# A change to a kernel

A Trainium2 kernel in raw Bass. Each change is traced through the code before it is run; then its result is given, and at the end why.

## The inputs

From the reference program:

~~~python
kernel_name = 'mk_vit_tower_d1_tok_img1024_r4_acc035'
~~~

The reference program's inputs, by name, type and shape:

~~~text
x: float32 [64, 3, 96, 96]
L0_tok_W1: float32 [768, 256]
L0_tok_b1: float32 [256]
L0_tok_W2: float32 [256, 256]
L0_tok_b2: float32 [256]
L0_attn_q_w: float32 [256, 256]
L0_attn_q_b: float32 [256]
L0_attn_k_w: float32 [256, 256]
L0_attn_k_b: float32 [256]
L0_attn_v_w: float32 [256, 256]
L0_attn_v_b: float32 [256]
L0_attn_o_w: float32 [256, 256]
L0_attn_o_b: float32 [256]
L0_ffn_task_ids: int32 [4]
L0_ffn_gw1: float32 [256, 512]
L0_ffn_gb1: float32 [512]
L0_ffn_gw2: float32 [512, 8]
L0_ffn_gb2: float32 [8]
L0_ffn_We1: float32 [8, 256, 512]
L0_ffn_be1: float32 [8, 512]
L0_ffn_We2: float32 [8, 512, 256]
L0_ffn_be2: float32 [8, 256]
L0_ffn_Ws1: float32 [256, 512]
L0_ffn_bs1: float32 [512]
L0_ffn_Ws2: float32 [512, 256]
L0_ffn_bs2: float32 [256]
~~~

## The kernel

This version passes the check below. Parts that the changes do not touch are left out, as marked.

~~~python
import concourse.bass as bass
from concourse import mybir
from contextlib import ExitStack
F32 = mybir.dt.float32
BF16 = mybir.dt.bfloat16
I32 = mybir.dt.int32
U32 = mybir.dt.uint32
ALU = mybir.AluOpType
ACT = mybir.ActivationFunctionType
AX = mybir.AxisListType
ds = bass.ds
P = 128
IMAGES, SEQ = 64, 36
D = 256
CD = D // P
KP = 768 // P
H, DH = 16, 16
HC = H // CD
HID = 512
CH = HID // P
E = 8
T = IMAGES * SEQ
NG = 3 * SEQ
GROUPS = -(-IMAGES // 3)
NL = T - (GROUPS - 1) * NG
ROW = D + 1 + E
REGION = T + P
DUMMY = E * REGION
TILES = 2 * T // P + E - 1
EPS = 1e-5
QUART = 4
C_ID = 0
C_MASK = C_ID + P
C_HEAD = C_MASK + NG
C_TRI = C_HEAD + HC
C_IOTA = C_TRI + P
C_BASE = C_IOTA + E
C_LT = C_BASE + E
C_J = C_LT + E * E
C_TOK = C_J + TILES * E
C_PADT = C_TOK + GROUPS
C_VALID = C_PADT + 1
C_N = C_VALID + 1
CHOOSE = 5
ROUTE = 16
PAIRS = GROUPS // 2
SENDS = 4
BLOCK = 32
VSTEP = DH + BLOCK
class Group:
    def __init__(self, turns, turn, r, count):
        self.turns, self.turn, self.r = turns, turn, r
        self.g = turn * turns + r
        self.par = r % 2
        known = isinstance(self.g, int)
        self.exists = not known or 0 <= self.g < count
        self.n = NL if known and self.g == GROUPS - 1 else NG
        self.n2 = NG + NL if known and self.g == PAIRS - 1 else 2 * NG
    def group(self, i):
        return Group(2, self.g, i, GROUPS)
    def is_number(self, g):
        return isinstance(self.g, int) and self.g == g
    def use(self, slots):
        return self.turn * (self.turns // slots) + self.r // slots + 1
def wait(engine, semaphore, value):
    if isinstance(value, int) and value <= 0:
        return
    engine.wait_ge(semaphore, value)
def wait_alone(engine, semaphore, value):
    if isinstance(value, int) and value <= 0:
        return
    engine.wait_ge(semaphore, value)
    if not isinstance(value, int):
        engine.nop(nofuse=True)
def pipeline(engine, step, depth, count=GROUPS, turns=2):
    start = -(-(depth + 2) // turns) * turns
    stop = (count - 1) // turns * turns
    def run(turn, u):
        step(lambda s: Group(turns, turn + (u - s) // turns, (u - s) % turns, count))
    for t in range(start):
        run(t // turns, t % turns)
    with engine.Fori(start // turns, stop // turns) as turn:
        for u in range(turns):
            run(turn, u)
    for t in range(stop, count + depth):
        run(t // turns, t % turns)
def head_at(i):
    c, s, b = i // HC, i // QUART % 2, i % QUART
    return c * HC + 2 * b + s
def spread(ap, shape):
    return ap.unsqueeze(1).broadcast_to(shape)
def spread_in(ap, shape):
    return ap.unsqueeze(2).broadcast_to(shape)
def vit_kernel(nc, a):
    ctx = ExitStack()
    with ctx:
        def sb(name, shape, dt=F32):
            return ctx.enter_context(nc.sbuf_tensor(name, shape, dt))
        def sem(name):
            return ctx.enter_context(nc.semaphore(name))
# ... lines 101 to 109 left out
        wv = wattn[:, CD * 2 * D:CD * 3 * D].rearrange("p (k n) -> p k n", k=CD)
# ... lines 111 to 144 left out
        def pair(*shape):
            return [piece(*shape), piece(*shape)]
# ... lines 147 to 150 left out
        q_t = pair(CD, NG)
# ... lines 152 to 160 left out
        xn_t = sb("xn_t", [P, CD, NG])
        k_t = sb("k_t", [P, CD, NG])
# ... lines 163 to 165 left out
        rsum_t = sb("rsum_t", [P, CD, NG])
# ... lines 167 to 182 left out
        before = [batch(E) for i in range(2)]
# ... lines 184 to 204 left out
        def late(*shape):
            n = shape[0] * (shape[1] if len(shape) > 1 else 1)
            v = routed[:, left[0]:left[0] + n]
            left[0] += n
            assert left[0] <= GROUPS * ROW
            return v if len(shape) == 1 else v.rearrange("p (c n) -> p c n", c=shape[0])
# ... lines 211 to 219 left out
        bank = [ctx.enter_context(nc.psum_tensor(f"bank{i}", [P, 512], F32)) for i in range(8)]
        def view(b, c, n):
            return bank[b][:, 0:c * NG].rearrange("p (c n) -> p c n", n=NG)[:, :, 0:n]
        S = {name: sem(name) for name in """
# ... lines 224 to 237 left out
        def _(sp):
            def load(dst, src, s, n=16):
                sp.dma_start(dst, src).then_inc(S[s], 16)
            load(w1, a["w1"], "w1_in")
            def load_patch(i):
                wait(sp, S["emb_done"], i * CD)
                src = a["patch"][ds(i * P, P), :]
                sp.dma_start(patch, src.rearrange("p (k n) -> p k n", k=KP)).then_inc(S["patch_in"], 16)
            load_patch(0)
            load(cols[:], a["cols"], "cols_in")
            load(const[:], a["const"], "const_in")
            load(w2, a["w2"], "w2_in")
            load(rows[:], a["rows"].broadcast_to([P, 4 * D]), "rows_in")
            load(wqk, a["wqk"], "wqk_in")
            load(wv, a["wv"], "wv_in")
            load(wo, a["wo"], "wo_in")
            load_patch(1)
            with sp.Fori(2, PAIRS) as i:
                load_patch(i)
            load(gw1[:], a["gw1"], "gw1_in")
            load(gw2[:], a["gw2"], "gw2_in")
            load(ws1[:], a["ws1"], "ws1_in")
            load(ws2[:], a["ws2"], "ws2_in")
            load(we1[:], a["we1"], "we1_in")
            sp.wait_ge(S["pv_done"], GROUPS)
            sp.wait_ge(S["rt_done"], GROUPS)
            load(we2, a["we2"], "late_in")
            sp.wait_ge(S["pad_set"], 1)
            sp.dma_start(a["slots"][DUMMY:DUMMY + P, :], pad[:]).then_inc(S["pads_in"], 16)
            sp.dma_start(a["acc"][T:T + P, :], pad[:, 0:D]).then_inc(S["acc_in"], 16)
            sp.wait_ge(S["tabled"], 1)
            for e in range(E):
                c = sp.value_load(count_i[0:1, e:e + 1], min_val=0, max_val=T)
                sp.dma_start(a["slots"][ds(c + e * REGION, P), :], pad[:]).then_inc(S["pads_in"], 16)
            sp.wait_ge(S["tabled"], 1)
            sp.wait_ge(S["sent_ready"], 1)
            load(be1r, a["be1"].broadcast_to([P, E * HID]), "late_in")
            load(be2r, a["be2"].broadcast_to([P, E * D]), "late_in")
            sp.wait_ge(S["pads_in"], 16 * (E + 1))
            for i in range(SENDS):
                sp.wait_ge(S[f"scatter{i}"], 16 * 2 * len(range(i, GROUPS, SENDS)))
            def tile_load(j, u):
                r = sp.value_load(table[0:1, ds(j, 1)], min_val=0, max_val=DUMMY)
                wait(sp, S["xet_done"], j - 3)
                wait(sp, S["meta_done"], j - 3)
                sp.dma_start(xe[u], a["slots"][ds(r, P), :]).then_inc(S[f"xe{u}_in"], 16)
            for j in range(4):
                tile_load(j, j)
            with sp.Fori(1, TILES // 4) as q:
                for u in range(4):
                    tile_load(q * 4 + u, u)
            for j in range(TILES // 4 * 4, TILES):
                tile_load(j, j % 4)
            sp.wait_ge(S["added"], 16 * TILES)
        @block.tensor
        def _(pe):
            mm = nc.tensor.matmul
            def embed(i, m, ks=range(KP)):
                pe.wait_ge(S["patch_in"], 16 * (i + 1))
                for k in ks:
                    last = mm(bank[3 - m][:, 0:2 * NG], w1[:, k, m * P:(m + 1) * P], patch[:, k, :],
                              start=k == 0, stop=k == KP - 1)
                if k == KP - 1:
                    last.then_inc(S["emb_done"], 1)
            def embed_ahead(G, ks):
                if G.exists and (not isinstance(G.turn, int) or G.turn + 1 < PAIRS):
                    wait(pe, S["probt_ready"], G.g * 4)
                    embed(G.turn + 1, G.r, ks)
            def token(G):
                n = G.n
                if G.is_number(0):
                    pe.wait_ge(S["w2_in"], 16)
                    pe.wait_ge(S["prep_dve"], 1)
                pe.wait_ge(S["silu_done"], G.turn + 1)
                wait(pe, S["v_ready"], G.g)
                for c in range(CD):
                    last = mm(bank[5][0:n, 0:D], silu[:, c, G.r * NG:G.r * NG + n], w2[:, c, :], start=c == 0, stop=c == CD - 1)
                last.then_inc(S["tok_done"], 1)
            def norm1_t(G):
                n = G.n
                if G.is_number(0):
                    pe.wait_ge(S["const_in"], 16)
                pe.wait_ge(S["ln1_done"], G.g + 1)
                wait(pe, S["rt_ready"], G.g - 1)
                for c in range(CD):
                    last = nc.tensor.transpose(bank[4][:, c * NG:c * NG + n], xn[0:n, c * P:(c + 1) * P],
                                               ident[0:n, 0:n])
                last.then_inc(S["t1_done"], 1)
            def project_qk(b, first, n):
                for c in range(CD):
                    m = first + c
                    for k in range(CD):
                        last = mm(bank[b][:, c * NG:c * NG + n], wqk[:, k, m * P:(m + 1) * P], xn_t[:, k, 0:n],
                                  start=k == 0, stop=k == CD - 1)
                last.then_inc(S["qk_done"], 1)
            def qkv(new, mid):
                G = new
                n = G.n
                if G.is_number(0):
                    for s in "wqk_in wv_in".split():
                        pe.wait_ge(S[s], 16)
                pe.wait_ge(S["xnt_ready"], G.g + 1)
                wait(pe, S["k_ready"], G.g)
                wait(pe, S["xn2t_ready"], G.g - 1)
                project_qk(6, CD, n)
                if mid.exists:
                    sums_t(mid)
                for k in range(CD):
                    last = mm(bank[5][0:n, 0:D], xn_t[:, k, 0:n], wv[:, k, :], start=k == 0, stop=k == CD - 1)
                last.then_inc(S["v_done"], 1)
                wait(pe, S["probt_ready"], G.g * 4)
                project_qk(0, 0, n)
            def scores(G):
                n = G.n
                pe.wait_ge(S["q_ready"], G.g + 1)
                for j in range(H // QUART):
                    pe.wait_ge(S["km_ready"], G.g * CD + j * QUART // HC + 1)
                    if j == 2:
                        pe.wait_ge(S["pre_done"], min(G.g + 3, CD * PAIRS) if isinstance(G.g, int) else G.g + 3)
                    wait(pe, S["probt_ready"], (G.g - 1) * 4 + j + 1)
                    o = view(j, QUART, n)[0:n]
                    c = j * QUART // HC
                    mm(o, q_t[G.par][:, c, 0:n], km[G.par][:, j * QUART:(j + 1) * QUART, 0:n], start=True,
                       stop=True).then_inc(S["score_done"], 1)
            def probs_t(G, j):
                n = G.n
                pe.wait_ge(S["exp_done"], G.g * 4 + j + 1)
                for i in range(QUART):
                    last = nc.tensor.transpose(bank[j][0:n, i * NG:i * NG + n], prob[0:n, j * QUART + i, 0:n],
                                               ident[0:n, 0:n])
                last.then_inc(S["pt_done"], 1)
            def values(G, j):
                n = G.n
                pe.wait_ge(S["v_ready"], G.g + 1)
                wait(pe, S["attt_ready"], G.g)
                c = j * QUART // HC
                pe.wait_ge(S["probt_ready"], G.g * 4 + j + 1)
                for b in range(QUART):
                    h, second = head_at(j * QUART + b), j % 2
                    at = DH + h * VSTEP - DH * second
                    last = mm(bank[7][b * BLOCK:(b + 1) * BLOCK, c * NG:c * NG + n],
                              v_wide[G.par][0:n, at:at + BLOCK], prob_t[0:n, j * QUART + b, 0:n],
                              start=not second, stop=bool(second))
                if j == H // QUART - 1:
                    last.then_inc(S["pv_done"], 1)
            def sums_t(G):
                n = G.n
                pe.wait_ge(S["rsum_done"], G.g * 3 + 3)
                nxt = min(G.g + 2, GROUPS) if isinstance(G.g, int) else G.g + 2
                pe.wait_ge(S["xnt_ready"], nxt)
                for c in range(CD):
                    last = nc.tensor.transpose(bank[4][:, (CD + c) * NG:(CD + c) * NG + n],
                                               rsum_w[0:n, c * HC:(c + 1) * HC, :].rearrange("p h d -> p (h d)"),
                                               ident[0:n, 0:n])
                last.then_inc(S["rt_done"], 1)
            def project(G):
                n = G.n
                if G.is_number(0):
                    pe.wait_ge(S["wo_in"], 16)
                pe.wait_ge(S["attt_ready"], G.g + 1)
                nxt = min(G.g + 2, GROUPS) if isinstance(G.g, int) else G.g + 2
                pe.wait_ge(S["k_ready"], nxt)
                wait(pe, S["xn2t_ready"], G.g)
                for c in range(CD):
                    last = mm(bank[6][0:n, 0:D], att_t[:, c, 0:n], wo[:, c, :], start=c == 0, stop=c == CD - 1)
                last.then_inc(S["o_done"], 1)
            def norm2_t(G):
                n = G.n
                pe.wait_ge(S["ln2_done"], G.g + 1)
                for c in range(CD):
                    last = nc.tensor.transpose(bank[6][:, c * NG:c * NG + n], xn2[0:n, c * P:(c + 1) * P],
                                               ident[0:n, 0:n])
                last.then_inc(S["t3_done"], 1)
            def hidden(G, w):
                n = G.n2
                for m in range(CH):
                    at = m % 2 * 2 * NG
                    for k in range(CD):
                        last = mm(bank[2 * G.par + m // 2][:, at:at + n], w[:, k, m * P:(m + 1) * P],
                                  xn2t_all[:, k, ds(G.g * 2 * NG, n)], start=k == 0, stop=k == CD - 1)
                return last
            def route_hidden(G):
                wait(pe, S["gelu_done"], G.g - 1)
                hidden(G, gw1).then_inc(S["gh_done"], 1)
            def start_b(i):
                pe.wait_ge(S["gw1_in"], 16)
                pe.wait_ge(S["xn2t_ready"], 2 * (i + 1))
                pe.wait_ge(S["probt_ready"], 4 * GROUPS)
                route_hidden(Group(2, 0, i, PAIRS))
            def step_a(at):
                new, mid, old = at(0), at(1), at(2)
                if mid.exists:
                    scores(mid)
                if old.exists:
                    project(old)
                if old.is_number(GROUPS - 1):
                    start_b(1)
                if mid.exists:
                    probs_t(mid, 0)
                if new.exists:
                    token(new)
                if mid.exists:
                    probs_t(mid, 1)
                    values(mid, 0)
                    probs_t(mid, 2)
                    values(mid, 1)
                    probs_t(mid, 3)
                    values(mid, 2)
                    values(mid, 3)
                embed_ahead(new, range(0, 2))
                if new.exists:
                    norm1_t(new)
                if old.exists:
                    norm2_t(old)
                embed_ahead(new, range(2, 4))
                if new.exists:
                    qkv(new, mid)
                elif mid.exists:
                    sums_t(mid)
                    start_b(0)
                embed_ahead(new, range(4, KP))
            pe.wait_ge(S["w1_in"], 16)
            for m in range(CD):
                embed(0, m)
            pipeline(pe, step_a, 2)
            def route_logits(G):
                n = G.n2
                pe.wait_ge(S["gelu_done"], G.g + 1)
                wait(pe, S["logit_out"], G.g - 1)
                for c in range(CH):
                    last = mm(bank[4 + G.par][0:E, 0:n], gw2[:, c, :], gh[G.par][:, c, 0:n], start=c == 0,
                              stop=c == CH - 1)
                last.then_inc(S["logit_done"], 1)
# ... lines 471 to 487 left out
            pe.wait_ge(S["xn2t_ready"], GROUPS)
            pe.wait_ge(S["rt_ready"], GROUPS)
            pe.wait_ge(S["attt_ready"], GROUPS)
            pipeline(pe, step_b, 2, PAIRS)
            def rank():
# ... lines 493 to 495 left out
                mm(ranks, ones[0:NG, 0:NG], before[1][0:NG].rearrange("p g e -> p (g e)"), start=False,
                   stop=True).then_inc(S["rank_done"], 1)
                mm(bank[7][0:1, 0:E], ones[0:NG, 0:1], count_all[0:NG, :], start=True, stop=True).then_inc(
                    S["totals_done"], 1)
            def shared_hidden(G):
                wait(pe, S["shgelu_done"], G.g - 1)
                hidden(G, ws1).then_inc(S["sh_done"], 1)
# ... lines 503 to 513 left out
            def step_c(at):
                if at(0).exists:
                    shared_hidden(at(0))
                if at(0).is_number(1):
                    rank()
                if at(1).exists:
                    shared_out(at(1))
            pe.wait_ge(S["ws1_in"], 16)
            pe.wait_ge(S["ws2_in"], 16)
            pe.wait_ge(S["gelu_done"], PAIRS)
            pipeline(pe, step_c, 1, PAIRS)
            pe.wait_ge(S["tabled"], 1)
            pe.wait_ge(S["we1_in"], 16)
            pe.wait_ge(S["late_in"], 48)
            pe.wait_ge(S["shgelu_done"], PAIRS)
            pe.wait_ge(S["acc_ready"], PAIRS)
            def expert_of(G):
                return pe.value_load(table[0:1, ds(G.g + TILES, 1)], min_val=0, max_val=E - 1)
# ... lines 532 to 562 left out
            def step_d(at):
# ... lines 564 to 568 left out
                    down(at(3))
                if at(2).exists:
                    hidden_t(at(2))
            pipeline(pe, step_d, 3, TILES, 4)
        @block.scalar
        def _(act):
            def act_tanh(G):
                wait(act, S["silu_done"], G.turn)
                act.wait_ge(S["pre_done"], (G.turn + 1) * CD)
                nc.scalar.activation(tanh_h[:], pre[:], ACT.Tanh, scale=0.5).then_inc(S["tanh_done"], 1)
            def act_rt(G):
                act.wait_ge(S["rt_done"], G.g + 1)
                nc.scalar.copy(rsum_t[:, :, 0:G.n], view(4, 2 * CD, G.n)[:, CD:, :]).then_inc(S["rt_ready"], 1)
            def act_exp(G, j):
                n = G.n
                act.wait_ge(S["diff_done"], G.g * 4 + j + 1)
                pj = prob[0:n, j * QUART:(j + 1) * QUART, 0:n]
                nc.scalar.activation(pj, pj, ACT.Exp, scale=DH ** -0.5).then_inc(S["exp_done"], 1)
            def act_probt(G, j):
                n = G.n
                act.wait_ge(S["pt_done"], G.g * 4 + j + 1)
                wait(act, S["pv_done"], G.g)
                nc.scalar.copy(prob_t[0:n, j * QUART:(j + 1) * QUART, 0:n], view(j, QUART, n)[0:n]).then_inc(
                    S["probt_ready"], 1)
            def act_xnt(G):
                act.wait_ge(S["t1_done"], G.g + 1)
                nc.scalar.copy(xn_t[:, :, 0:G.n], view(4, CD, G.n)).then_inc(S["xnt_ready"], 1)
            def act_xn2t(G):
                act.wait_ge(S["t3_done"], G.g + 1)
                nc.scalar.copy(xn2t_all[:, :, ds(G.g * NG, G.n)], view(6, CD, G.n)).then_inc(S["xn2t_ready"], 1)
            def act_qk(G, i, dst, b):
                n = G.n
                act.wait_ge(S["qk_done"], G.g * 2 + i + 1)
                for c in range(CD):
                    m = (1 - i) * CD + c
                    last = nc.scalar.activation(dst[:, c, 0:n], bank[b][:, c * NG:c * NG + n], ACT.Identity,
                                                bias=qkbc[:, m:m + 1])
                last.then_inc(S["q_ready" if i else "k_ready"], 1)
            def step_a(at):
                new, mid, old = at(0), at(1), at(2)
                if new.exists and new.r == 0:
                    act_tanh(new)
                if mid.exists:
                    act_exp(mid, 0)
                    act_exp(mid, 1)
                    act_probt(mid, 0)
                    act_exp(mid, 2)
                    act_probt(mid, 1)
                    act_exp(mid, 3)
                    act_probt(mid, 2)
                    act_probt(mid, 3)
                if new.exists:
                    act_xnt(new)
                if old.exists:
                    act_xn2t(old)
                if new.exists:
                    wait(act, S["km_ready"], new.g * CD)
                    act_qk(new, 0, k_t, 6)
                if mid.exists:
                    act_rt(mid)
                if new.exists:
                    act_qk(new, 1, q_t[new.par], 0)
            act.wait_ge(S["cols_in"], 16)
            nc.scalar.activation(warm[:], cols[:, 0:1], ACT.Tanh)
            pipeline(act, step_a, 2)
            def act_gelu(G):
                act.wait_ge(S["gh_done"], G.g + 1)
                wait(act, S["logit_done"], G.g - 1)
                gelu(G, ACT.Gelu, gb1c).then_inc(S["gelu_done"], 1)
            def gelu(G, function, bias):
                n = G.n2
                for m in range(CH):
                    at = m % 2 * 2 * NG
                    last = nc.scalar.activation(gh[G.par][:, m, 0:n], bank[2 * G.par + m // 2][:, at:at + n],
                                                function, bias=bias[:, m:m + 1])
                return last
            def step_b(at):
                if at(0).exists:
                    act_gelu(at(0))
            pipeline(act, step_b, 2, PAIRS)
            act.wait_ge(S["choose"], CHOOSE * GROUPS)
            nc.scalar.activation(num[0:NG], num[0:NG], ACT.Tanh, scale=0.5).then_inc(S["htanh_done"], 1)
            def act_shared(G):
                act.wait_ge(S["sh_done"], G.g + 1)
                act.wait_ge(S["logit_done"], PAIRS)
                wait(act, S["so_done"], G.g - 1)
                gelu(G, ACT.Gelu_apprx_tanh, bs1c).then_inc(S["shgelu_done"], 1)
            def acc_store(G):
                act.wait_ge(S["acc_ready"], G.g + 1)
                if G.n2 == 2 * NG:
                    src = resid[0:NG, ds(G.g * 2 * D, 2 * D)].rearrange("p (i d) -> p i d", i=2)
# ... lines 660 to 666 left out
            def step_c(at):
                if at(0).exists:
                    act_shared(at(0))
                if at(2).exists:
                    acc_store(at(2))
            pipeline(act, step_c, 2, PAIRS)
            def act_rows(G):
                act.wait_ge(S["xet_done"], G.g + 1)
                nc.scalar.copy(xe_t[G.par][:, :, :], bank[G.par][:, 0:D].rearrange("p (c n) -> p c n", c=CD)).then_inc(
                    S["xet_ready"], 1)
            def act_egelu(G):
                act.wait_ge(S["epre_done"], G.g + 1)
                wait(act, S["eht_done"], G.g - 1)
                nc.scalar.activation(ehid[G.par][:, :], epre[:, :], ACT.Gelu_apprx_tanh).then_inc(S["egelu_done"], 1)
            def step_d(at):
                if at(0).exists:
                    act_rows(at(0))
                if at(1).exists:
                    act_egelu(at(1))
            pipeline(act, step_d, 3, TILES, 4)
        @block.vector
        def _(dve):
            V = nc.vector
            dve.wait_ge(S["const_in"], 16)
            dve.wait_ge(S["w2_in"], 16)
            V.tensor_scalar(w2, w2, 0.5, None, ALU.mult)
            V.memset(ones[:], 1.0).then_inc(S["prep_dve"], 1)
            def dve_pre(i, m, done):
                dve.wait_ge(S["emb_done"], done)
                wait(dve, S["silu_done"], i)
                V.tensor_scalar(pre[:, m, :], bank[3 - m][:, 0:2 * NG], b1c[:, m:m + 1], None,
                                ALU.add).then_inc(S["pre_done"], 1)
            def pre_ahead(G):
                if not isinstance(G.turn, int) or G.turn + 1 < PAIRS:
                    dve_pre(G.turn + 1, G.r, G.g + CD + 1)
            def dve_silu(G):
                dve.wait_ge(S["tanh_done"], G.turn + 1)
                wait(dve, S["tok_done"], G.g)
                V.scalar_tensor_tensor(out=silu[:], in0=tanh_h[:], scalar=1.0, in1=pre[:],
                                       op0=ALU.add, op1=ALU.mult).then_inc(S["silu_done"], 1)
            def largest(G, j):
                n = G.n
                pj = prob[0:n, j * QUART:(j + 1) * QUART, 0:n]
                dve.wait_ge(S["score_done"], G.g * 4 + j + 1)
                wait(dve, S["pt_done"], (G.g - 1) * 4 + j + 1)
                wait(dve, S["rsum_done"], (G.g - 1) * 3 + 1)
                mask = spread(const[0:n, C_MASK:C_MASK + n], [n, QUART, n])
                V.tensor_tensor(pj, view(j, QUART, n)[0:n], mask, ALU.add).then_inc(S["mask_done"], 1)
                dve.wait_ge(S["mask_done"], G.g * 4 + j + 1)
                wait(dve, S["diff_done"], (G.g - 1) * 4 + j + 1)
                V.reduce_max(smax[0:n, j * QUART:(j + 1) * QUART], pj, AX.X).then_inc(S["smax_done"], 1)
            def dve_token(G):
                n = G.n
                dve.wait_ge(S["tok_done"], G.g + 1)
                wait(dve, S["base_done"], G.g)
                V.tensor_tensor(tok[0:n, :], bank[5][0:n, 0:D], b2r[0:n, :], ALU.add).then_inc(S["ln1_stat"], 1)
                wait_alone(dve, S["ln1_stat"], G.g * 3 + 1)
                V.bn_stats(stat[0:n, 0, :], tok[0:n, :]).then_inc(S["ln1_stat"], 1)
                wait_alone(dve, S["ln1_stat"], G.g * 3 + 2)
                V.bn_aggr(mv[0:n, 0, :], stat[0:n, 0:1, :]).then_inc(S["ln1_stat"], 1)
            def dve_norm1(G):
                n = G.n
                dve.wait_ge(S["ln1_rstd"], G.g * 2 + 2)
                wait(dve, S["t1_done"], G.g)
                V.tensor_scalar(xn[0:n, :], tok[0:n, :], mv[0:n, 0, 0:1], rstd[0:n, 0, :], ALU.subtract,
                                ALU.mult).then_inc(S["ln1_done"], 1)
            def dve_residual(G):
                n = G.n
                r = resid[0:n, ds(G.g * D, D)]
                dve.wait_ge(S["o_done"], G.g + 1)
                dve.wait_ge(S["base_done"], G.g + 1)
                V.tensor_tensor(r, bank[6][0:n, 0:D], r, ALU.add).then_inc(S["x1_done"], 1)
                wait_alone(dve, S["x1_done"], G.g + 1)
                V.bn_stats(stat[0:n, 1, :], r).then_inc(S["ln2_stat"], 1)
                wait_alone(dve, S["ln2_stat"], G.g * 2 + 1)
                V.bn_aggr(mv[0:n, 1, :], stat[0:n, 1:2, :]).then_inc(S["ln2_stat"], 1)
            def dve_norm2(G):
                n = G.n
                dve.wait_ge(S["ln2_rstd"], G.g * 2 + 2)
                wait(dve, S["t3_done"], G.g)
                wait(dve, S["routed_ready"], G.g)
                V.tensor_scalar(xn2[0:n, :], resid[0:n, ds(G.g * D, D)], mv[0:n, 1, 0:1], rstd[0:n, 1, :],
                                ALU.subtract, ALU.mult).then_inc(S["ln2_done"], 1)
            def dve_sums(G):
                n = G.n
                r = S["rsum_done"]
                dve.wait_ge(S["exp_done"], G.g * 4 + 4)
                for c in range(CD):
                    last = V.reduce_sum(rsum[0:n, c * HC:(c + 1) * HC].rearrange("p (b s) -> p s b", s=2),
                                        prob[0:n, c * HC:(c + 1) * HC, 0:n].rearrange("p (s b) k -> p s b k", s=2),
                                        AX.X)
                last.then_inc(r, 1)
                dve.wait_ge(r, G.g * 3 + 1)
                V.reciprocal(rsum[0:n, :], rsum[0:n, :]).then_inc(r, 1)
                dve.wait_ge(r, G.g * 3 + 2)
                wait(dve, S["rt_done"], G.g)
                V.tensor_copy(rsum_w[0:n, :, :], spread_in(rsum[0:n, :], [n, H, DH])).then_inc(r, 1)
            def dve_attention(G):
                n = G.n
                dve.wait_ge(S["pv_done"], G.g + 1)
                dve.wait_ge(S["rt_ready"], G.g + 1)
                wait(dve, S["o_done"], G.g)
                V.tensor_tensor(att_t[:, :, 0:n], view(7, CD, n), rsum_t[:, :, 0:n], ALU.mult).then_inc(
                    S["attt_ready"], 1)
            def dve_values(G):
                n = G.n
                dve.wait_ge(S["v_done"], G.g + 1)
                dst = v_wide[G.par][0:n, DH:].rearrange("p (h d) -> p h d", d=VSTEP)[:, :, 0:DH]
                V.tensor_tensor(dst, bank[5][0:n, 0:D].rearrange("p (h d) -> p h d", d=DH),
                                vbr[0:n, :].rearrange("p (h d) -> p h d", d=DH), ALU.add).then_inc(S["v_ready"], 1)
            def step_a(at):
                new, mid, old = at(0), at(1), at(2)
                if mid.exists:
                    largest(mid, 0)
                    largest(mid, 1)
                if new.exists and new.r == 0:
                    dve_silu(new)
                if mid.exists:
                    largest(mid, 2)
                    largest(mid, 3)
                if old.exists:
                    dve_residual(old)
                if new.exists:
                    dve_token(new)
                if old.exists:
                    dve_norm2(old)
                if new.exists:
                    dve_norm1(new)
                if mid.exists:
                    dve_sums(mid)
                if mid.exists:
                    dve_attention(mid)
                if new.exists:
                    dve_values(new)
                    pre_ahead(new)
            dve.wait_ge(S["cols_in"], 16)
            dve.wait_ge(S["rows_in"], 16)
            dve.wait_ge(S["v_zeroed"], 1)
            for m in range(CD):
                dve_pre(0, m, CD)
            pipeline(dve, step_a, 2)
            def dve_logits(G):
                wait(dve, S["logitt_done"], G.g - 1)
                dve.wait_ge(S["logit_done"], G.g + 1)
                V.tensor_scalar(logit_t[G.par][:, 0:G.n2], bank[4 + G.par][0:E, 0:G.n2], gb2c, None,
                                ALU.add).then_inc(S["logit_out"], 1)
            def choose(pair, i):
                G = pair.group(i)
# ... lines 815 to 821 left out
                V.max_index(whose[0:n, :], order[0:n, :], logit[0:n, :]).then_inc(r, 1)
                V.tensor_scalar(of_group(num, E, G), logit[0:n, :], order[0:n, 0:1], None, ALU.subtract).then_inc(r, 1)
                dve.wait_ge(r, G.g * CHOOSE + 4)
                V.tensor_copy(of_group(topf, 2, G), whose[0:n, 0:2]).then_inc(r, 1)
            def of_group(x, width, G):
                return x[0:G.n].rearrange("p g e -> p (g e)")[:, ds(G.g * width, width)]
            def step_b(at):
                if at(1).exists:
                    dve_logits(at(1))
                if at(2).exists:
                    choose(at(2), 0)
                    choose(at(2), 1)
# ... lines 834 to 838 left out
            def dve_shared(pair):
# ... lines 840 to 845 left out
                for i in range(2):
                    G = pair.group(i)
# ... lines 848 to 852 left out
            def after(instruction):
                nth[0] += 1
                instruction.then_inc(rt, 1)
                dve.wait_ge(rt, nth[0])
# ... lines 857 to 893 left out
            def then(instruction):
                done[0] += 1
                instruction.then_inc(st, 1)
                dve.wait_ge(st, done[0])
            def by_expert(x):
                return spread(x, [1, TILES, E])
# ... lines 900 to 921 left out
            def table_sums():
                then(V.tensor_tensor(tb[3], tb[0], tb[2], ALU.mult))
                then(V.tensor_tensor(tb[4], tb[0], by_expert(const[0:1, C_IOTA:C_IOTA + E]), ALU.mult))
                then(V.reduce_sum(table_f[:, 0:TILES], tb[3], AX.X))
                then(V.reduce_sum(table_f[:, TILES:2 * TILES], tb[4], AX.X))
            def table_idle():
                then(V.reduce_sum(table_f[:, 2 * TILES:], tb[0], AX.X))
                then(V.tensor_scalar(table_f[:, 2 * TILES:], table_f[:, 2 * TILES:], -float(DUMMY), float(DUMMY),
                                     ALU.mult, ALU.add))
                then(V.tensor_tensor(table_f[:, 0:TILES], table_f[:, 0:TILES], table_f[:, 2 * TILES:], ALU.add))
                V.tensor_copy(table[:, :], table_f[:, 0:2 * TILES]).then_inc(S["tabled"], 1)
            def build(pair, i):
                G, slot = pair.group(i), 2 * pair.par + i
                n = G.n
                wait(dve, S[f"scatter{slot}"], (pair.use(2) - 1) * 32)
                V.tensor_copy(sent[slot][0:n, :], routed[0:n, ds(G.g * ROW, ROW)])
                V.tensor_copy(slot_now[slot][0:n, :], slot_f[0:n, ds(G.g * 2, 2)]).then_inc(S["sent_ready"], 1)
# ... lines 939 to 948 left out
            def expert_of(G):
                return dve.value_load(table[0:1, ds(G.g + TILES, 1)], min_val=0, max_val=E - 1)
# ... lines 951 to 960 left out
            def dve_eht(G):
                dve.wait_ge(S["eht_done"], G.g + 1)
                V.tensor_copy(ehid_t[G.par][:, :, :],
                              bank[4 + G.par][:, :].rearrange("p (c n) -> p c n", c=CH)).then_inc(S["eht_ready"], 1)
            def dve_ey(G):
# ... lines 966 to 971 left out
                dve.wait_ge(S["ey_steps"], G.g * 2 + 1)
                V.tensor_scalar(eout[G.par][:, :], ey[:, :], egate[G.r][:, :], None, ALU.mult).then_inc(
                    S["ey_steps"], 1)
            def step_d(at):
# ... lines 976 to 984 left out
        def _(pool):
            G_ = nc.gpsimd
# ... lines 987 to 993 left out
            pool.wait_ge(S["rows_in"], 16)
            def pool_rstd(G, i, stat_sem, steps, rstd_sem):
                n = G.n
                wait_alone(pool, S[stat_sem], (G.g + 1) * steps)
                G_.tensor_scalar(rstd[0:n, i, :], mv[0:n, i, 1:2], EPS, None, ALU.add).then_inc(S[rstd_sem], 1)
                pool.wait_ge(S[rstd_sem], G.g * 2 + 1)
                G_.tensor_tensor(rstd[0:n, i, :], rstd[0:n, i, :], expo[0:n, :], ALU.pow).then_inc(S[rstd_sem], 1)
            def pool_below(G, j):
                n = G.n
                pj = prob[0:n, j * QUART:(j + 1) * QUART, 0:n]
                pool.wait_ge(S["smax_done"], G.g * 4 + j + 1)
                G_.tensor_tensor(pj, pj, spread_in(smax[0:n, j * QUART:(j + 1) * QUART], [n, QUART, n]),
                                 ALU.subtract).then_inc(S["diff_done"], 1)
            def pool_base(G):
                n = G.n
                G_.tensor_tensor(resid[0:n, ds(G.g * D, D)], tok[0:n, :], obr[0:n, :], ALU.add).then_inc(
                    S["base_done"], 1)
            def pool_keep(G):
                n = G.n
                r = resid[0:n, ds(G.g * D, D)]
                wait_alone(pool, S["ln2_done"], G.g + 1)
                G_.tensor_copy(routed[0:n, ds(G.g * ROW, D)], xn2[0:n, :]).then_inc(S["routed_ready"], 1)
                G_.tensor_tensor(r, r, bs2r[0:n, :], ALU.add).then_inc(S["pool_steps"], 1)
            def pool_keys(G):
                n = G.n
                pool.wait_ge(S["k_ready"], G.g + 1)
                for c in range(CD):
                    last = G_.tensor_tensor(km[G.par][:, c * HC:(c + 1) * HC, 0:n],
                                            spread(k_t[:, c, 0:n], [P, HC, n]),
                                            spread_in(const[:, C_HEAD:C_HEAD + HC], [P, HC, n]), ALU.mult)
                    last.then_inc(S["km_ready"], 1)
            def step_a(at):
                new, mid, old = at(0), at(1), at(2)
                if mid.exists:
                    for j in range(H // QUART):
                        pool_below(mid, j)
                if old.exists:
                    pool_rstd(old, 1, "ln2_stat", 2, "ln2_rstd")
                if new.exists:
                    pool_rstd(new, 0, "ln1_stat", 3, "ln1_rstd")
                if new.exists:
                    pool_base(new)
                if old.exists:
                    pool_keep(old)
                if new.exists:
                    pool_keys(new)
            pipeline(pool, step_a, 2)
            def send(G):
                n = G.n
                wait_alone(pool, S["sent_ready"], G.g + 1)
                for k in range(2):
                    G_.indirect_dma_start(
                        out=a["slots"],
                        out_offset=bass.IndirectOffsetOnAxis(ap=slot_now[G.r][0:n, k:k + 1], axis=0),
                        in_=sent[G.r][0:n, :], in_offset=None).then_inc(S[f"scatter{G.r}"], 16)
            def step_c(at):
                if at(0).exists:
                    send(at(0))
            pipeline(pool, step_c, 1, GROUPS, SENDS)
            def add_rows(G):
                pool.wait_ge(S["ey_steps"], (G.g + 1) * 2)
                wait_alone(pool, S["added"], G.g * 16)
                G_.indirect_dma_start(
                    out=a["acc"], out_offset=bass.IndirectOffsetOnAxis(ap=etok[G.r][:, 0:1], axis=0),
                    in_=eout[G.par][:, :], in_offset=None, compute_op=ALU.add).then_inc(S["added"], 16)
            def step_d(at):
                if at(3).exists:
                    add_rows(at(3))
            pool.wait_ge(S["acc_in"], 16 * (PAIRS + 1 + 1))
            pipeline(pool, step_d, 3, TILES, 4)
            pool.wait_ge(S["added"], 16 * TILES)
# ... lines 1065 to 1083 left out
def kernel(**inputs):
# ... lines 1085 to 1088 left out
    C, G, PS = 3, 6, 16
    def chunks(w):
        return np.ascontiguousarray(w.reshape(-1, P, w.shape[-1]).transpose(1, 0, 2))
# ... lines 1092 to 1117 left out
    a = {k[3:]: nc.dram_tensor(k, v.shape, F32, kind="ExternalInput").ap() for k, v in arrays.items()}
    a["slots"] = nc.dram_tensor("slots", [DUMMY + P, ROW], F32, kind="Internal").ap()
    a["acc"] = nc.dram_tensor("out_acc", [T + P, D], F32, kind="ExternalOutput").ap()
# ... lines 1121 to 1124 left out
~~~

## The check

Each version is built for the chip and then run in the instruction-level simulator with its race detector on. The run must end, and the outputs must be finite and agree with the reference within bounds. A version can fail by a data race, a semaphore race, a deadlock, NaN or inf, wrong values, a read of memory that it has not written, or a refusal by the build. The simulator fills memory that was never written with NaN and refuses most reads of bytes that still belong to an earlier tile.

## Change 1, to the kernel above

~~~diff
--- before.py
+++ after.py
@@ -84,6 +84,15 @@
             run(turn, u)
     for t in range(stop, count + depth):
         run(t // turns, t % turns)
+def ahead(G):
+    number = G.g + 3
+    if isinstance(number, int) and number >= CD * PAIRS:
+        return None
+    return number, G.turn + 1 + G.r, 1 - G.r
+def silu_due(G):
+    return G.exists and G.r == 1 and (not isinstance(G.turn, int) or G.turn + 1 < PAIRS)
+def at_most(value, most):
+    return min(value, most) if isinstance(value, int) else value
 def head_at(i):
     c, s, b = i // HC, i // QUART % 2, i % QUART
     return c * HC + 2 * b + s
@@ -300,16 +309,16 @@
                 if k == KP - 1:
                     last.then_inc(S["emb_done"], 1)
             def embed_ahead(G, ks):
-                if G.exists and (not isinstance(G.turn, int) or G.turn + 1 < PAIRS):
+                if G.exists and ahead(G):
                     wait(pe, S["probt_ready"], G.g * 4)
-                    embed(G.turn + 1, G.r, ks)
+                    embed(*ahead(G)[1:], ks)
             def token(G):
                 n = G.n
                 if G.is_number(0):
                     pe.wait_ge(S["w2_in"], 16)
                     pe.wait_ge(S["prep_dve"], 1)
                 pe.wait_ge(S["silu_done"], G.turn + 1)
-                wait(pe, S["v_ready"], G.g)
+                wait(pe, S["rt_ready"], G.g - 1)
                 for c in range(CD):
                     last = mm(bank[5][0:n, 0:D], silu[:, c, G.r * NG:G.r * NG + n], w2[:, c, :], start=c == 0, stop=c == CD - 1)
                 last.then_inc(S["tok_done"], 1)
@@ -318,7 +327,7 @@
                 if G.is_number(0):
                     pe.wait_ge(S["const_in"], 16)
                 pe.wait_ge(S["ln1_done"], G.g + 1)
-                wait(pe, S["rt_ready"], G.g - 1)
+                wait(pe, S["k_ready"], G.g)
                 for c in range(CD):
                     last = nc.tensor.transpose(bank[4][:, c * NG:c * NG + n], xn[0:n, c * P:(c + 1) * P],
                                                ident[0:n, 0:n])
@@ -330,30 +339,29 @@
                         last = mm(bank[b][:, c * NG:c * NG + n], wqk[:, k, m * P:(m + 1) * P], xn_t[:, k, 0:n],
                                   start=k == 0, stop=k == CD - 1)
                 last.then_inc(S["qk_done"], 1)
-            def qkv(new, mid):
-                G = new
-                n = G.n
+            def keys(G):
                 if G.is_number(0):
-                    for s in "wqk_in wv_in".split():
-                        pe.wait_ge(S[s], 16)
+                    pe.wait_ge(S["wqk_in"], 16)
                 pe.wait_ge(S["xnt_ready"], G.g + 1)
-                wait(pe, S["k_ready"], G.g)
+                project_qk(4, CD, G.n)
+            def queries(G):
+                wait(pe, S["probt_ready"], G.g * 4)
+                project_qk(0, 0, G.n)
+            def own_values(G):
+                n = G.n
+                if G.is_number(0):
+                    pe.wait_ge(S["wv_in"], 16)
                 wait(pe, S["xn2t_ready"], G.g - 1)
-                project_qk(6, CD, n)
-                if mid.exists:
-                    sums_t(mid)
                 for k in range(CD):
-                    last = mm(bank[5][0:n, 0:D], xn_t[:, k, 0:n], wv[:, k, :], start=k == 0, stop=k == CD - 1)
+                    last = mm(bank[6][0:n, 0:D], xn_t[:, k, 0:n], wv[:, k, :], start=k == 0, stop=k == CD - 1)
                 last.then_inc(S["v_done"], 1)
-                wait(pe, S["probt_ready"], G.g * 4)
-                project_qk(0, 0, n)
             def scores(G):
                 n = G.n
                 pe.wait_ge(S["q_ready"], G.g + 1)
                 for j in range(H // QUART):
                     pe.wait_ge(S["km_ready"], G.g * CD + j * QUART // HC + 1)
                     if j == 2:
-                        pe.wait_ge(S["pre_done"], min(G.g + 3, CD * PAIRS) if isinstance(G.g, int) else G.g + 3)
+                        pe.wait_ge(S["pre_done"], at_most(G.g + 4, CD * PAIRS))
                     wait(pe, S["probt_ready"], (G.g - 1) * 4 + j + 1)
                     o = view(j, QUART, n)[0:n]
                     c = j * QUART // HC
@@ -383,10 +391,9 @@
             def sums_t(G):
                 n = G.n
                 pe.wait_ge(S["rsum_done"], G.g * 3 + 3)
-                nxt = min(G.g + 2, GROUPS) if isinstance(G.g, int) else G.g + 2
-                pe.wait_ge(S["xnt_ready"], nxt)
+                pe.wait_ge(S["ln1_done"], at_most(G.g + 2, GROUPS))
                 for c in range(CD):
-                    last = nc.tensor.transpose(bank[4][:, (CD + c) * NG:(CD + c) * NG + n],
+                    last = nc.tensor.transpose(bank[5][:, c * NG:c * NG + n],
                                                rsum_w[0:n, c * HC:(c + 1) * HC, :].rearrange("p h d -> p (h d)"),
                                                ident[0:n, 0:n])
                 last.then_inc(S["rt_done"], 1)
@@ -395,8 +402,7 @@
                 if G.is_number(0):
                     pe.wait_ge(S["wo_in"], 16)
                 pe.wait_ge(S["attt_ready"], G.g + 1)
-                nxt = min(G.g + 2, GROUPS) if isinstance(G.g, int) else G.g + 2
-                pe.wait_ge(S["k_ready"], nxt)
+                pe.wait_ge(S["v_ready"], at_most(G.g + 2, GROUPS))
                 wait(pe, S["xn2t_ready"], G.g)
                 for c in range(CD):
                     last = mm(bank[6][0:n, 0:D], att_t[:, c, 0:n], wo[:, c, :], start=c == 0, stop=c == CD - 1)
@@ -426,6 +432,10 @@
                 route_hidden(Group(2, 0, i, PAIRS))
             def step_a(at):
                 new, mid, old = at(0), at(1), at(2)
+                if new.exists:
+                    token(new)
+                if new.is_number(0):
+                    embed(1, 0)
                 if mid.exists:
                     scores(mid)
                 if old.exists:
@@ -434,28 +444,30 @@
                     start_b(1)
                 if mid.exists:
                     probs_t(mid, 0)
-                if new.exists:
-                    token(new)
-                if mid.exists:
                     probs_t(mid, 1)
                     values(mid, 0)
                     probs_t(mid, 2)
                     values(mid, 1)
+                if new.exists:
+                    norm1_t(new)
+                if mid.exists:
                     probs_t(mid, 3)
                     values(mid, 2)
                     values(mid, 3)
-                embed_ahead(new, range(0, 2))
-                if new.exists:
-                    norm1_t(new)
+                if new.exists:
+                    keys(new)
+                embed_ahead(new, range(0, 3))
+                if mid.exists:
+                    sums_t(mid)
+                if new.exists:
+                    queries(new)
+                embed_ahead(new, range(3, KP))
                 if old.exists:
                     norm2_t(old)
-                embed_ahead(new, range(2, 4))
-                if new.exists:
-                    qkv(new, mid)
-                elif mid.exists:
-                    sums_t(mid)
+                if new.exists:
+                    own_values(new)
+                if mid.is_number(GROUPS - 1):
                     start_b(0)
-                embed_ahead(new, range(4, KP))
             pe.wait_ge(S["w1_in"], 16)
             for m in range(CD):
                 embed(0, m)
@@ -572,13 +584,13 @@
             pipeline(pe, step_d, 3, TILES, 4)
         @block.scalar
         def _(act):
-            def act_tanh(G):
-                wait(act, S["silu_done"], G.turn)
-                act.wait_ge(S["pre_done"], (G.turn + 1) * CD)
+            def act_tanh(i):
+                wait(act, S["silu_done"], i)
+                act.wait_ge(S["pre_done"], (i + 1) * CD)
                 nc.scalar.activation(tanh_h[:], pre[:], ACT.Tanh, scale=0.5).then_inc(S["tanh_done"], 1)
             def act_rt(G):
                 act.wait_ge(S["rt_done"], G.g + 1)
-                nc.scalar.copy(rsum_t[:, :, 0:G.n], view(4, 2 * CD, G.n)[:, CD:, :]).then_inc(S["rt_ready"], 1)
+                nc.scalar.copy(rsum_t[:, :, 0:G.n], view(5, CD, G.n)).then_inc(S["rt_ready"], 1)
             def act_exp(G, j):
                 n = G.n
                 act.wait_ge(S["diff_done"], G.g * 4 + j + 1)
@@ -606,30 +618,32 @@
                 last.then_inc(S["q_ready" if i else "k_ready"], 1)
             def step_a(at):
                 new, mid, old = at(0), at(1), at(2)
-                if new.exists and new.r == 0:
-                    act_tanh(new)
+                if silu_due(new):
+                    act_tanh(new.turn + 1)
                 if mid.exists:
                     act_exp(mid, 0)
                     act_exp(mid, 1)
                     act_probt(mid, 0)
                     act_exp(mid, 2)
                     act_probt(mid, 1)
+                if new.exists:
+                    act_xnt(new)
+                if mid.exists:
                     act_exp(mid, 3)
                     act_probt(mid, 2)
                     act_probt(mid, 3)
                 if new.exists:
-                    act_xnt(new)
+                    wait(act, S["km_ready"], new.g * CD)
+                    act_qk(new, 0, k_t, 4)
+                if mid.exists:
+                    act_rt(mid)
+                if new.exists:
+                    act_qk(new, 1, q_t[new.par], 0)
                 if old.exists:
                     act_xn2t(old)
-                if new.exists:
-                    wait(act, S["km_ready"], new.g * CD)
-                    act_qk(new, 0, k_t, 6)
-                if mid.exists:
-                    act_rt(mid)
-                if new.exists:
-                    act_qk(new, 1, q_t[new.par], 0)
             act.wait_ge(S["cols_in"], 16)
             nc.scalar.activation(warm[:], cols[:, 0:1], ACT.Tanh)
+            act_tanh(0)
             pipeline(act, step_a, 2)
             def act_gelu(G):
                 act.wait_ge(S["gh_done"], G.g + 1)
@@ -697,11 +711,12 @@
                 V.tensor_scalar(pre[:, m, :], bank[3 - m][:, 0:2 * NG], b1c[:, m:m + 1], None,
                                 ALU.add).then_inc(S["pre_done"], 1)
             def pre_ahead(G):
-                if not isinstance(G.turn, int) or G.turn + 1 < PAIRS:
-                    dve_pre(G.turn + 1, G.r, G.g + CD + 1)
-            def dve_silu(G):
-                dve.wait_ge(S["tanh_done"], G.turn + 1)
-                wait(dve, S["tok_done"], G.g)
+                if ahead(G):
+                    number, i, m = ahead(G)
+                    dve_pre(i, m, number + 1)
+            def dve_silu(i):
+                dve.wait_ge(S["tanh_done"], i + 1)
+                wait(dve, S["tok_done"], i * 2)
                 V.scalar_tensor_tensor(out=silu[:], in0=tanh_h[:], scalar=1.0, in1=pre[:],
                                        op0=ALU.add, op1=ALU.mult).then_inc(S["silu_done"], 1)
             def largest(G, j):
@@ -772,38 +787,41 @@
                 n = G.n
                 dve.wait_ge(S["v_done"], G.g + 1)
                 dst = v_wide[G.par][0:n, DH:].rearrange("p (h d) -> p h d", d=VSTEP)[:, :, 0:DH]
-                V.tensor_tensor(dst, bank[5][0:n, 0:D].rearrange("p (h d) -> p h d", d=DH),
+                V.tensor_tensor(dst, bank[6][0:n, 0:D].rearrange("p (h d) -> p h d", d=DH),
                                 vbr[0:n, :].rearrange("p (h d) -> p h d", d=DH), ALU.add).then_inc(S["v_ready"], 1)
             def step_a(at):
                 new, mid, old = at(0), at(1), at(2)
+                if new.exists:
+                    dve_token(new)
                 if mid.exists:
                     largest(mid, 0)
                     largest(mid, 1)
-                if new.exists and new.r == 0:
-                    dve_silu(new)
+                if new.exists:
+                    dve_norm1(new)
+                if new.is_number(0):
+                    dve_pre(1, 0, 3)
                 if mid.exists:
                     largest(mid, 2)
                     largest(mid, 3)
                 if old.exists:
                     dve_residual(old)
-                if new.exists:
-                    dve_token(new)
+                if mid.exists:
+                    dve_sums(mid)
                 if old.exists:
                     dve_norm2(old)
-                if new.exists:
-                    dve_norm1(new)
-                if mid.exists:
-                    dve_sums(mid)
+                if silu_due(new):
+                    dve_silu(new.turn + 1)
                 if mid.exists:
                     dve_attention(mid)
                 if new.exists:
+                    pre_ahead(new)
                     dve_values(new)
-                    pre_ahead(new)
             dve.wait_ge(S["cols_in"], 16)
             dve.wait_ge(S["rows_in"], 16)
             dve.wait_ge(S["v_zeroed"], 1)
             for m in range(CD):
                 dve_pre(0, m, CD)
+            dve_silu(0)
             pipeline(dve, step_a, 2)
             def dve_logits(G):
                 wait(dve, S["logitt_done"], G.g - 1)
@@ -1024,19 +1042,18 @@
                     last.then_inc(S["km_ready"], 1)
             def step_a(at):
                 new, mid, old = at(0), at(1), at(2)
+                if new.exists:
+                    pool_rstd(new, 0, "ln1_stat", 3, "ln1_rstd")
                 if mid.exists:
                     for j in range(H // QUART):
                         pool_below(mid, j)
                 if old.exists:
                     pool_rstd(old, 1, "ln2_stat", 2, "ln2_rstd")
                 if new.exists:
-                    pool_rstd(new, 0, "ln1_stat", 3, "ln1_rstd")
-                if new.exists:
                     pool_base(new)
+                    pool_keys(new)
                 if old.exists:
                     pool_keep(old)
-                if new.exists:
-                    pool_keys(new)
             pipeline(pool, step_a, 2)
             def send(G):
                 n = G.n
~~~

### Trace

1. Hunks in order.
- New helpers `ahead`, `silu_due`, `at_most`: which embed half is computed early, and when tanh and silu run.
- `embed_ahead`: takes pair and half from `ahead(G)`; banks 2 and 3, `patch_in`, `emb_done`.
- `token`: bank 5, now waits `rt_ready` instead of `v_ready`.
- `norm1_t`: bank 4, now waits `k_ready`.
- `qkv` split into `keys` (bank 4), `queries` (bank 0) and `own_values` (bank 6).
- `scores`: `pre_done` threshold raised to G.g + 4, capped at 22.
- `sums_t`: moves to bank 5, waits `ln1_done`. `project`: waits `v_ready`.
- PE `step_a` reordered, with an extra `embed(1, 0)` at group 0.
- ACT: `act_tanh(i)`, `act_rt` from bank 5, k from bank 4, new order, `act_tanh(0)` in front.
- DVE: `pre_ahead`, `dve_silu(i)`, `dve_values` from bank 6, new order, `dve_silu(0)` in front.
- Pool: rstd(new) first, keys before keep.

2. Constants. IMAGES = 64 gives GROUPS = 22, PAIRS = 11, CD * PAIRS = 22. For `pipeline(pe, step_a, 2)`: start = ceil(4/2)*2 = 4 and stop = 21 // 2 * 2 = 20. Unrolled t = 0..3, `engine.Fori(2, 10)` covers t = 4..19 with a turn that is not an int, then t = 20..23 unrolled. The tail beginning at `range(stop, ...)` fixes the loop's end as exclusive.

3. First trips of the embed chain. `embed(0, 0)` and `embed(0, 1)` raise `emb_done` to 2. `dve_pre(0, m, 2)` gives `pre_done` 2; `act_tanh(0)`, then `dve_silu(0)` give `silu_done` 1. At t = 0 `token(0)` needs `silu_done` 1, met. `embed(1, 0)` writes bank 3, whose reader `dve_pre(0, 0)` ended before that silu. `ahead` at g = 0 gives number 3, i = 1, m = 1, so bank 2 and `emb_done` 4. DVE runs `dve_pre(1, 0, 3)` and then `dve_pre(1, 1, 4)`. At t = 1, `scores(0)` at j = 2 wants `pre_done` 4, met; `act_tanh(1)` wants 4, met; number 4 gives `embed(2, 0)`, with `patch_in` 48 from `load_patch(2)`, which waits `emb_done` 4. The start is consistent.

4. Does bank 5 conflict between token and sums? `token(g)` waits `rt_ready` >= g - 1, so the ACT copy of group g - 2, the previous step's mid, has been made. `sums_t(mid)` waits `ln1_done` >= mid + 2 = new + 1, and `dve_norm1(new)` follows the bank 5 read in `dve_token(new)` with its stats chain. Closed by those two waits.

5. Does bank 4 conflict? `norm1_t(g)` waits `k_ready` >= g, so the k copies of g - 1 are complete; `keys(g)` waits `xnt_ready` g + 1, so the transposed rows are read out. `act_xnt(g)` overwrites `xn_t` after `t1_done`, and PE issues `norm1_t(g)` after `own_values(g - 1)`. The Trainium skill's TensorE page states that matmuls complete in program order, so the old reads have ended.

6. Bank 6: `project(old)` waits `v_ready` >= old + 2 and `xn2t_ready` >= old; `norm2_t` waits `ln2_done`, behind the residual's read; `own_values(new)` waits `xn2t_ready` >= new - 1, the norm2 copy of this step's old. Each overwrite has its reader waited for. Banks 2 and 3 for embed: `wait(pe, S["probt_ready"], G.g * 4)` covers all of mid's copies, and the next `scores` waits `pre_done` g + 4 at j = 2, so the early embed has been read.

7. Does a middle trip make progress? At t = 10 (new 10, mid 9, old 8), DVE's `dve_norm1(10)` needs Pool's rstd, now first on Pool after `dve_token`. ACT's `act_xnt(10)` sits after `act_probt(9, 1)`; PE's `norm1_t(10)` sits after `values(9, 1)`, which needs exactly that probt. `dve_residual(8)` needs `project(8)`, after all of `scores(9)`; `pre_done` 13 comes from number 12, made at t = 9. `act_rt(9)` needs `sums_t(9)`, after `keys(10)`, whose `k_ready` follows. `dve_attention` then gets `rt_ready`. No circle here.

8. Last loop trip: turn = 9, u = 1, so new has g = 19, r = 1. In `ahead`, `number = G.g + 3` is 22 at run time. The guard is `if isinstance(number, int) and number >= CD * PAIRS`, and in the loop number is not an int, so the guard yields no None. The traced body for r = 1 always returns turn + 2 and half 0, so this trip executes `embed(11, 0)`. Does a load exist for pair 11? The old guard's last loop trip asked for turn + 1 = 10, which exists; the new one reaches one further.

9. Follow the wait. `pe.wait_ge(S["patch_in"], 16 * (i + 1))` with i = 11 needs 192. SP issues `load_patch(0)`, `load_patch(1)` and `sp.Fori(2, PAIRS)` for 2..10: eleven loads, 11 * 16 = 176. No other printed line increments `patch_in`. PE therefore stops inside the first `embed_ahead(new, range(0, 3))` of t = 19, before `sums_t(18)`.

10. Can another engine release it? ACT stands at `act_rt(18)` for `rt_done` 19, DVE at `dve_attention(18)` for `rt_ready` 19, and SP, after its remaining loads, at `pv_done` 22, which needs PE. Even without PE's stall, DVE's `pre_ahead` at g = 19 asks `emb_done` 23. Nothing can raise `patch_in` to 192.

11. Remaining symbolic bounds. `silu_due` at turn 9 gives pair 10, which exists, and turn 10 is an int in the tail and is refused. `at_most` for mid g = 18 in the loop gives 22, exactly the cap; mid 19 falls in the unrolled tail. Only `ahead` overruns, because its two-turn lead at r = 1 outgrows the loop's end.

12. Weighing. The bank moves and the reordered waits close in steps 4 to 7, and the left-out lines (such as `piece`) do not affect the `patch_in` count. The one fault is certain on every schedule: at group 19 PE waits for a twelfth patch load that is never issued. The forecast is a hang; a race met earlier is unlikely.

Verdict before the run: it deadlocks (chance of passing: 3 in 100).

### Result

The version deadlocked.

~~~text
DeadlockException: Deadlock detected!
simulate(): machine quiescent with 30 timeline(s) still parked — deadlock:
  core 0 I-1066: parked on SemWait { wait: SyncWait { sync_type: semaphore, id: 114, ant_name: Some("patch_in"), wait_mode: sem_ge_reg, wait_value: None, wait_reg: Some("PE_tmp_1063") }, receive_overhead_ns: 29 }
  core 0 I-3192: parked on SemWait { wait: SyncWait { sync_type: semaphore, id: 145, ant_name: Some("rt_done"), wait_mode: sem_ge_reg, wait_value: None, wait_reg: Some("Activation_tmp_3101") }, receive_overhead_ns: 8 }
  core 0 I-4041: parked on SemWait { wait: SyncWait { sync_type: semaphore, id: 146, ant_name: Some("rt_ready"), wait_mode: sem_ge_reg, wait_value: None, wait_reg: Some("DVE_tmp_3785") }, receive_overhead_ns: 11 }
  core 0 I-5932: parked on SemWait { wait: SyncWait { sync_type: semaphore, id: 124, ant_name: Some("ln1_stat"), wait_mode: sem_ge_imm, wait_value: Some(63), wait_reg: None }, receive_overhead_ns: 35 }
[cut]
~~~

## Trying a fix

Step 8 found this fault. I-1066 is PE's parked `patch_in` wait; `rt_done` and `rt_ready` park ACT and DVE behind it. The repair must make g = 19 an integer for `ahead` on PE and DVE, since `pre_ahead` overruns there too. The message is cut.

~~~diff
--- before.py
+++ after.py
@@ -73,7 +73,7 @@
     if not isinstance(value, int):
         engine.nop(nofuse=True)
-def pipeline(engine, step, depth, count=GROUPS, turns=2):
+def pipeline(engine, step, depth, count=GROUPS, turns=2, spare=0):
     start = -(-(depth + 2) // turns) * turns
-    stop = (count - 1) // turns * turns
+    stop = (count - 1 - spare) // turns * turns
     def run(turn, u):
         step(lambda s: Group(turns, turn + (u - s) // turns, (u - s) % turns, count))
@@ -472,5 +472,5 @@
             for m in range(CD):
                 embed(0, m)
-            pipeline(pe, step_a, 2)
+            pipeline(pe, step_a, 2, spare=2)
             def route_logits(G):
                 n = G.n2
@@ -823,5 +823,5 @@
                 dve_pre(0, m, CD)
             dve_silu(0)
-            pipeline(dve, step_a, 2)
+            pipeline(dve, step_a, 2, spare=2)
             def dve_logits(G):
                 wait(dve, S["logitt_done"], G.g - 1)
~~~

With `spare=2`, stop is 19 // 2 * 2 = 18, so the loops end with group 17 and number 20. Group 18 makes the last half, number 21; group 19 gets None on both engines. `patch_in` then needs 176 and `emb_done` 22, both supplied. Other engines keep their loops, as semaphore counts depend on G.g alone. Risks are the longer unrolled code and a race in the reordered banks that the hang hid; the printed waits appear to cover those. Chance of passing: 86 in 100.

The patched version passed the check.

The pass confirms that both shortened loops, taken together, end the hang, and no race that the forecast feared was reported; neither `spare=2` was tested alone, and the patched version was not run on a chip. It cures the fault, keeping every overlap for two more unrolled groups. "Must" is too strong: going back to the old lead `G.turn + 1` on both engines would also stay within the eleven pairs, though it would give up the longer lead, and the timing of tanh and silu, the `pre_done` threshold in `scores` and the extra `embed(1, 0)` and `dve_pre(1, 0, 3)` would have to go back with it. "On G.g alone" is false: `token` waits for `G.turn + 1`, though its values stay the same.

## Why change 1 failed

The deciding rule is the code's: a wait above the total of all increments never ends. A chip running this program would hang too (not run). Before the change the lead was `G.turn + 1`, which inside the rolled loop reached pair 10 at most, the last pair that has a load. The guard that works on integers alone was therefore enough, because it had work to do only in the unrolled tail.

The trace in hindsight. Steps 8 and 9 decided it: the guard that is inert inside the loop, then the count of loads. Both hold. The result agrees with step 10: it prints waits for `patch_in`, for `rt_done` on ACT and for `rt_ready` on DVE. The group numbers of these waits are in registers, and SP's position does not appear in the cut message. It also bears out step 7's progress up to that trip, since Pool had reached the `ln1_stat` wait of group 20. The patched version's pass supports step 12's view that the bank moves and reordered waits were sound. No deciding step rested on left-out lines.

To carry over. When a change lengthens the lead of work done ahead inside a rolled loop, evaluate the last rolled trip with numbers, because a guard of the form `isinstance(number, int) and ...` cannot stop it there; compare the pair it asks for with the loads issued.
